# A change to a kernel

A Trainium2 kernel in raw Bass. Each change is traced through the code before it is run; then its result is given, and at the end why.

## The inputs

The reference program's inputs, by name, type and shape:

~~~text
L0_attn_values: float32 [8, 256, 128]
L0_attn_input_weights: float32 [128, 128]
L0_attn_output_weight: float32 [128, 128]
L0_ffn_centroids: float32 [8, 128]
L0_ffn_ln_g: float32 [8, 128]
L0_ffn_ln_b: float32 [8, 128]
L0_ffn_W1: float32 [8, 128, 512]
L0_ffn_b1: float32 [8, 512]
L0_ffn_W2: float32 [8, 512, 128]
L0_ffn_b2: float32 [8, 128]
~~~

## The kernel

This version passes the check below.

~~~python
import concourse.bass as bass
from concourse import mybir
from contextlib import ExitStack
ATTN_STD = (1.0, 2.0, 4.0, 8.0)
ATTN_OFFSET = (-1.0, -2.0, -4.0, -8.0)
def attention_moe_block(nc, x_d, wi_d, wo_d, cent_d, lng_d, lnb_d, w1_d, b1_d, w2_d, b2_d, toep_d, out_d):
    fp32, bf16, f16, i32 = mybir.dt.float32, mybir.dt.bfloat16, mybir.dt.float16, mybir.dt.int32
    u32 = mybir.dt.uint32
    ALU, ACT, AX = mybir.AluOpType, mybir.ActivationFunctionType, mybir.AxisListType
    P = 128
    B, L, D = x_d.shape
    E, _, F = w1_d.shape
    T = B * L
    NT = T // P
    FB = F // P
    CAP = NT + E - 1
    NG = len(ATTN_STD)
    HD = D // (2 * NG)
    HALF = NT // 2
    NB = HALF // 2
    EPS = 1e-5
    S = 64.0
    ROW = D + 4
    CE = D + E
    NR = 2 * E + FB * E
    REGION = T + P
    SPARE = CAP - NT
    NOWHERE = 2 * T
    GT = 4
    rows_dram = nc.dram_tensor("expert_rows", [E * REGION + SPARE * P, ROW], fp32, kind="Internal").ap()
    b2_dram = nc.dram_tensor("b2_parts", [3, E, D], bf16, kind="Internal").ap()
    x_view = x_d.rearrange("b l d -> (b l) d").rearrange("(t p) d -> p t d", p=P)
    out_rows = out_d.rearrange("b l d -> (b l) d")
    ctx = ExitStack()
    with ctx:
        def sb(name, shape, dt=fp32):
            return ctx.enter_context(nc.sbuf_tensor(name, shape, dt))
        def sem(name):
            return ctx.enter_context(nc.semaphore(name))
        bank = [ctx.enter_context(nc.psum_tensor(f"bank{i}", [P, 512], fp32)) for i in range(8)]
        ident = sb("ident", [P, P])
        ones_bf = sb("ones_bf", [P, P], bf16)
        before = sb("before", [P, P], bf16)
        tile_no = sb("tile_no", [1, CAP])
        tile_thr = sb("tile_thr", [P, NT])
        first_wt = sb("first_wt", [P, E])
        region0 = sb("region0", [P, E])
        pad = sb("pad", [P, SPARE, ROW])
        ones_e = sb("ones_e", [P, E])
        eps_t = sb("eps_t", [P, 4])
        cent = sb("cent", [E, D])
        small = sb("small", [NR, D])
        smallT = sb("smallT", [P, NR])
        centring = sb("centring", [P, CE])
        wi = sb("wi", [P, D])
        wo = sb("wo", [P, D])
        wxc = sb("wxc", [P, CE])
        woc = sb("woc", [P, CE])
        toep = sb("toep", [P, NG, 3 * P])
        w1 = sb("w1", [P, E, F])
        w1f = sb("w1f", [P, F])
        w1h = sb("w1h", [P, E * F], f16)
        w1l = sb("w1l", [P, E * F], f16)
        w2 = sb("w2", [P, E * FB * D])
        b1s = sb("b1s", [P, E * FB])
        b2 = sb("b2", [E, D])
        b2r = sb("b2r", [E, 2, D])
        b2e = sb("b2e", [E, 3, D], bf16)
        b2p = sb("b2p", [3, E * D], bf16)
        ones3 = sb("ones3", [3, P], bf16)
        gS = sb("gS", [P, E])
        x = sb("x", [P, NT, D])
        xT = sb("xT", [P, NT, P])
        v = sb("v", [P, NT, D])
        xc = sb("xc", [P, NT, E])
        att = sb("att", [P, 4, NB, D])
        attT = sb("attT", [P, 4, NB, P])
        st1 = sb("st1", [P, NT, 6])
        mv1 = sb("mv1", [P, NT, 2])
        rs1 = sb("rs1", [P, NT])
        sq_junk = sb("sq_junk", [P, D])
        ssq = sb("ssq", [P, NT])
        rso = sb("rso", [P, NT])
        x1 = sb("x1", [P, NT, ROW])
        st2 = sb("st2", [P, NT, 6])
        ocr = sb("ocr", [P, NT, E])
        lg = sb("lg", [P, NT, E])
        colsum = sb("colsum", [P, 1])
        csum = sb("csum", [E, 1])
        mx = sb("mx", [P, NT])
        key = sb("key", [P, NT, E])
        hot = sb("hot", [P, 4, 2 * GT + 1, E], bf16)
        base = sb("base", [P, 5, E])
        posf = sb("posf", [P, NT, E])
        pos = sb("pos", [P, NT], i32)
        free_i = sb("free_i", [1, E], i32)
        count = sb("count", [1, E])
        cmpt = sb("cmpt", [1, E, NT])
        ntile = sb("ntile", [1, E])
        tend = sb("tend", [1, E])
        skip = sb("skip", [1, E])
        past = sb("past", [1, CAP, E])
        jump = sb("jump", [1, CAP, E])
        ef = sb("ef", [1, CAP])
        rf = sb("rf", [1, CAP])
        etab = sb("etab", [1, CAP], i32)
        rtab = sb("rtab", [1, CAP], i32)
        xg = sb("xg", [P, CAP, ROW])
        xn = sb("xn", [P, 3, D])
        xh = sb("xh", [P, 2, P], f16)
        xl = sb("xl", [P, 2, P], f16)
        h = sb("h", [P, 3, FB, P])
        z = sb("z", [P, 2, D])
        st3 = sb("st3", [P, 2, 6])
        mv3 = sb("mv3", [P, 2, 2])
        sd3 = sb("sd3", [P, 2])
        rs3 = sb("rs3", [P, 2])
        nm3 = sb("nm3", [P, 2])
        zn = sb("zn", [P, 2, D])
        o = sb("o", [P, CAP, D])
        l_cent, l_small, l_wi, l_wo, l_toep = sem("l_cent"), sem("l_small"), sem("l_wi"), sem("l_wo"), sem("l_toep")
        l_x = [sem(f"l_x{q}") for q in range(4)]
        l_w1 = [sem(f"l_w1{q}") for q in range(2)]
        l_w2, l_b2 = sem("l_w2"), sem("l_b2")
        c_pool, c_dve, c_pad, p_b2, s_b2, l_b2p = (sem("c_pool"), sem("c_dve"), sem("c_pad"), sem("p_b2"), sem("s_b2"),
                                                   sem("l_b2p"))
        p_cent, p_wi, p_T, p_w, p_wo, p_woc, p_smallT = (sem("p_cent"), sem("p_wi"), sem("p_T"), sem("p_w"), sem("p_wo"),
                                                        sem("p_woc"), sem("p_smallT"))
        p_gS, p_w1f, p_w1h, p_w1l, p_b1, p_b1s = (sem("p_gS"), sem("p_w1f"), sem("p_w1h"), sem("p_w1l"),
                                                  sem("p_b1"), sem("p_b1s"))
        a_st, a_var, a_sd, a_rs = sem("a_st"), sem("a_var"), sem("a_sd"), sem("a_rs")
        a_T, a_Te, a_v, a_ve, a_c, a_ce = (sem("a_T"), sem("a_Te"), sem("a_v"), sem("a_ve"), sem("a_c"), sem("a_ce"))
        a_o, a_sq, a_osd, a_ors, a_x1, a_oc, a_oe = (sem("a_o"), sem("a_sq"), sem("a_osd"), sem("a_ors"),
                                                     sem("a_x1"), sem("a_oc"), sem("a_oe"))
        a_st2, a_var2, a_sd2, a_row, a_lg = sem("a_st2"), sem("a_var2"), sem("a_sd2"), sem("a_row"), sem("a_lg")
        s_rows, s_pad = sem("s_rows"), sem("s_pad")
        r_key, r_place, r_dve, r_hot, r_rank, r_pos, r_free, r_tab = (sem("r_key"), sem("r_place"), sem("r_dve"), sem("r_hot"), sem("r_rank"), sem("r_pos"),
                                                     sem("r_free"), sem("r_tab"))
        g_x = [sem(f"g_x{i}") for i in range(2)]
        s_out = sem("s_out")
        e_xn, e_xT, e_xh, e_xl, e_h1a, e_h1b, e_ha, e_hb = (
            sem("e_xn"), sem("e_xT"), sem("e_xh"), sem("e_xl"), sem("e_h1a"), sem("e_h1b"),
            sem("e_ha"), sem("e_hb"))
        e_nm = sem("e_nm")
        e_y, e_z, e_st, e_var, e_sd, e_rs, e_zn, e_o = (sem("e_y"), sem("e_z"), sem("e_st"), sem("e_var"),
                                                       sem("e_sd"), sem("e_rs"), sem("e_zn"), sem("e_o"))
        bT = [bank[0], bank[1]]
        bV = [bank[2], bank[3]]
        bC = [bank[4], bank[5]]
        bO = [bank[6], bank[7], bank[2], bank[3]]
        def pair(b):
            return b[:, 0:2 * CE].rearrange("p (t c) -> p t c", c=CE)
        rank = bank[0][:, 0:(GT + 1) * E].rearrange("p (t e) -> p t e", e=E)
        b1_ps = bank[4][:, 0:E * FB]
        psX = [bank[0], bank[1]]
        psHa = [bank[2], bank[3]]
        psHb = [bank[4], bank[5]]
        psY = [bank[6], bank[7]]
        def otiles(n):
            hf, qb, bp = n // 4, (n // 2) % 2, n % 2
            t0 = HALF * hf + qb + 4 * bp
            return t0, t0 + 2
        def gtiles(gr):
            t0 = HALF * (gr // 2) + gr % 2
            return slice(t0, t0 + 7, 2)
        def experts(engine):
            return nc.values_load_multi_w_load_instructions(
                etab[0:1, :], engines=(engine,), min_val=0, max_val=E - 1,
                skip_runtime_bounds_check_because="counts of 0 and more, bounded by the minimum with E - 1")[1]
        block = ctx.enter_context(nc.Block())
        @block.sync
        def _(sp):
            for q in range(4):
                sp.dma_start(x[:, 4 * q:4 * q + 4, :], x_view[:, 4 * q:4 * q + 4, :]).then_inc(l_x[q], 16)
            for q in range(2):
                sp.dma_start(w1[:, 4 * q:4 * q + 4, :], w1_d[4 * q:4 * q + 4].rearrange("e d f -> d e f"))\
                    .then_inc(l_w1[q], 16)
            sp.dma_start(w2[:, :].rearrange("p (e f d) -> p e f d", e=E, f=FB),
                         w2_d.rearrange("e (f p) d -> p e f d", p=P)).then_inc(l_w2, 16)
            sp.wait_ge(p_b2, 5)
            sp.dma_start(b2_dram.rearrange("k e d -> e k d"), b2e[:, :, :]).then_inc(s_b2, 16)
            sp.wait_ge(s_b2, 16)
            sp.dma_start(b2p[:, :], b2_dram.rearrange("k e d -> k (e d)")).then_inc(l_b2p, 16)
            sp.wait_ge(c_pad, 2)
            sp.dma_start(rows_dram[E * REGION:E * REGION + SPARE * P, :].rearrange("(s p) c -> p s c", p=P),
                         pad[:, :, :]).then_inc(s_pad, 16)
            sp.wait_ge(r_free, 1)
            for e in range(E):
                row = sp.value_load(free_i[0:1, e:e + 1], min_val=e * REGION, max_val=e * REGION + T)
                sp.dma_start(rows_dram[bass.ds(row, P), :], pad[:, 0, :]).then_inc(s_pad, 16)
            sp.wait_ge(r_tab, 2)
            sp.wait_ge(s_rows, 16 * NT)
            sp.wait_ge(s_pad, 16 * (E + 1))
            for j in range(CAP):
                row = sp.value_load(rtab[0:1, j:j + 1], min_val=0, max_val=E * REGION + SPARE * P - P)
                if j >= 2:
                    sp.wait_ge(g_x[j % 2], 16 * (j // 2))
                sp.dma_start(xg[:, j, :], rows_dram[bass.ds(row, P), :]).then_inc(g_x[j % 2], 16)
        @block.gpsimd
        def _(pool):
            g = nc.gpsimd
            g.memset(ident[:, :], 0.0).then_inc(c_pool, 1)
            g.memset(before[:, :], 1.0).then_inc(c_pool, 1)
            pool.wait_ge(c_pool, 2)
            g.affine_select(out=ident[:, :], in_=ident[:, :], compare_op=ALU.not_equal, fill=1.0, base=0,
                            pattern=[[-1, P]], channel_multiplier=1).then_inc(c_pool, 1)
            g.affine_select(out=before[:, :], in_=before[:, :], compare_op=ALU.is_gt, fill=0.0, base=0,
                            pattern=[[1, P]], channel_multiplier=-1).then_inc(c_pool, 1)
            g.iota(tile_no[:, :], pattern=[[1, CAP]], base=0, channel_multiplier=0,
                   allow_small_or_imprecise_dtypes=True).then_inc(c_pool, 1)
            g.iota(tile_thr[:, :], pattern=[[P, NT]], base=0, channel_multiplier=0,
                   allow_small_or_imprecise_dtypes=True).then_inc(c_pool, 1)
            g.iota(first_wt[:, :], pattern=[[-1, E]], base=E, channel_multiplier=0,
                   allow_small_or_imprecise_dtypes=True).then_inc(c_pool, 1)
            g.iota(region0[:, :], pattern=[[REGION, E]], base=0, channel_multiplier=0,
                   allow_small_or_imprecise_dtypes=True).then_inc(c_pool, 1)
            g.iota(x1[:, :, ROW - 1].bitcast(i32), pattern=[[P, NT]], base=0, channel_multiplier=1)\
                .then_inc(c_pool, 1)
            g.memset(pad[:, :, 0:ROW - 1], 0.0).then_inc(c_pad, 1)
            g.iota(pad[:, :, ROW - 1].bitcast(i32), pattern=[[0, SPARE]], base=NOWHERE, channel_multiplier=0)\
                .then_inc(c_pad, 1)
            pool.wait_ge(l_b2, 16)
            g.tensor_scalar(b2r[:, 0, :], b2[:, :], S, 1.0, ALU.mult, ALU.mult).then_inc(p_b2, 1)
            pool.wait_ge(p_b2, 1)
            g.tensor_copy(b2e[:, 0, :], b2r[:, 0, :]).then_inc(p_b2, 1)
            pool.wait_ge(p_b2, 2)
            g.tensor_tensor(b2r[:, 1, :], b2r[:, 0, :], b2e[:, 0, :], ALU.subtract).then_inc(p_b2, 1)
            pool.wait_ge(p_b2, 3)
            g.tensor_copy(b2e[:, 1, :], b2r[:, 1, :]).then_inc(p_b2, 1)
            pool.wait_ge(p_b2, 4)
            g.tensor_tensor(b2e[:, 2, :], b2r[:, 1, :], b2e[:, 1, :], ALU.subtract).then_inc(p_b2, 1)
            pool.wait_ge(p_gS, 1)
            for e in range(E):
                if e % 4 == 0:
                    pool.wait_ge(l_w1[e // 4], 16)
                if e:
                    pool.wait_ge(p_w1l, e)
                cols = slice(e * F, (e + 1) * F)
                g.tensor_scalar(w1f[:, :], w1[:, e, :], gS[:, e:e + 1], 1.0, ALU.mult, ALU.mult).then_inc(p_w1f, 1)
                pool.wait_ge(p_w1f, e + 1)
                pool.wait_ge(p_w1h, e + 1)
                g.tensor_tensor(w1l[:, cols], w1f[:, :], w1h[:, cols], ALU.subtract).then_inc(p_w1l, 1)
            for gr in range(4):
                pool.wait_ge(a_row, gr + 1)
                pool.wait_ge(r_pos, gr + 1)
                for k, t in enumerate(range(NT)[gtiles(gr)]):
                    g.indirect_dma_start(
                        out=rows_dram, out_offset=bass.IndirectOffsetOnAxis(
                            ap=pos[:, 4 * gr + k:4 * gr + k + 1].bitcast(u32), axis=0),
                        in_=x1[:, t, :], in_offset=None).then_inc(s_rows, 16)
            for j in range(CAP):
                pool.wait_ge(e_zn, j + 1)
                g.tensor_tensor(o[:, j, :], zn[:, j % 2, :], xg[:, j, 0:D], ALU.add).then_inc(e_o, 1)
                pool.wait_ge(e_o, j + 1)
                g.indirect_dma_start(out=out_rows, out_offset=bass.IndirectOffsetOnAxis(
                                         ap=xg[:, j, ROW - 1:ROW].bitcast(u32), axis=0),
                                     in_=o[:, j, :], in_offset=None, bounds_check=T - 1, oob_is_err=False)\
                    .then_inc(s_out, 16)
            pool.wait_ge(s_out, 16 * CAP)
        @block.scalar
        def _(act):
            s = nc.scalar
            act.dma_start(cent[:, :], cent_d).then_inc(l_cent, 16)
            act.dma_start(wi[:, :], wi_d).then_inc(l_wi, 16)
            act.dma_start(wo[:, :], wo_d).then_inc(l_wo, 16)
            act.dma_start(toep[:, :, :], toep_d.rearrange("p (g c) -> p g c", g=NG)).then_inc(l_toep, 16)
            act.dma_start(small[0:E, :], lng_d).then_inc(l_small, 16)
            act.dma_start(small[E:2 * E, :], lnb_d).then_inc(l_small, 16)
            act.dma_start(small[2 * E:NR, :], b1_d.rearrange("e (f p) -> (e f) p", p=P)).then_inc(l_small, 16)
            act.dma_start(b2[:, :], b2_d).then_inc(l_b2, 16)
            act.wait_ge(c_dve, 4)
            s.activation(sq_junk[:, 0:1], eps_t[:, 0:1], ACT.Sqrt, bias=eps_t[:, 0:1])
            def evac_T(n):
                dst = xT[:, 4 * n:4 * n + 4, :] if n < 4 else attT[:, n - 4, :, :]
                act.wait_ge(a_T, n + 1)
                s.activation(dst, bT[n % 2][:, :].rearrange("p (t c) -> p t c", c=P), ACT.Copy).then_inc(a_Te, 1)
            def sd_1(q):
                act.wait_ge(a_var, 4 * q + 4)
                s.activation(rs1[:, 4 * q:4 * q + 4], mv1[:, 4 * q:4 * q + 4, 1], ACT.Sqrt, bias=eps_t[:, 0:1])\
                    .then_inc(a_sd, 1)
            def evac_C(c):
                act.wait_ge(a_c, c + 1)
                s.activation(att[:, c, :, :], bC[c % 2][:, :].rearrange("p (b d) -> p b d", d=D), ACT.Copy)\
                    .then_inc(a_ce, 1)
            def o_stats(n):
                act.wait_ge(a_o, n + 1)
                for k, t in enumerate(otiles(n)):
                    if 2 * n + k:
                        act.wait_ge(a_sq, 2 * n + k)
                    s.activation(sq_junk[:, :], pair(bO[n % 4])[:, k, 0:D], ACT.Square, accum_out=ssq[:, t:t + 1])\
                        .then_inc(a_sq, 1)
                t0, t1 = otiles(n)
                act.wait_ge(a_sq, 2 * n + 2)
                s.activation(rso[:, t0:t1 + 1:2], ssq[:, t0:t1 + 1:2], ACT.Sqrt, bias=eps_t[:, 0:1], scale=1.0 / D)\
                    .then_inc(a_osd, 1)
            def sd_2(gr):
                t0 = HALF * (gr // 2) + gr % 2
                act.wait_ge(a_var2, 4 * gr + 4)
                var = x1[:, t0:t0 + 7:2, D + 1]
                s.activation(x1[:, t0:t0 + 7:2, D + 2], var, ACT.Sqrt, bias=eps_t[:, 1:2], scale=1.0 / S ** 2)\
                    .then_inc(a_sd2, 1)
                s.activation(x1[:, t0:t0 + 7:2, D + 1], var, ACT.Sqrt, bias=eps_t[:, 2:3], scale=1.0 + EPS)\
                    .then_inc(a_sd2, 1)
            def w1_high(e):
                act.wait_ge(l_w1[e // 4], 16)
                act.wait_ge(p_gS, 1)
                s.activation(w1h[:, e * F:(e + 1) * F], w1[:, e, :], ACT.Copy, scale=gS[:, e:e + 1])\
                    .then_inc(p_w1h, 1)
            evac_T(0)
            sd_1(0)
            evac_T(1)
            sd_1(1)
            evac_T(2)
            sd_1(2)
            evac_T(3)
            sd_1(3)
            evac_C(0)
            evac_C(1)
            for e in range(2):
                w1_high(e)
            evac_T(4)
            evac_T(5)
            evac_C(2)
            evac_C(3)
            evac_T(6)
            evac_T(7)
            for n in range(8):
                o_stats(n)
                if n < 6:
                    w1_high(2 + n)
                if n in (2, 4, 6):
                    sd_2(n // 2 - 1)
            sd_2(3)
            def high(j):
                act.wait_ge(e_xT, j + 1)
                if j >= 2:
                    act.wait_ge(e_h1b, j - 1)
                s.activation(xh[:, j % 2, :], psX[j % 2][:, 0:P], ACT.Copy).then_inc(e_xh, 1)
            def hidden_a(j):
                act.wait_ge(e_h1a, j + 1)
                if j >= 3:
                    act.wait_ge(e_y, j - 2)
                for f in range(3):
                    last = s.activation(h[:, j % 3, f, :], psHa[j % 2][:, f * P:(f + 1) * P], ACT.Relu,
                                        bias=b1s[:, bass.ds(expert[j] * FB + f, 1)])
                last.then_inc(e_ha, 1)
            def sd_3(j):
                act.wait_ge(e_var, j + 1)
                s.activation(sd3[:, j % 2:j % 2 + 1], mv3[:, j % 2, 1:2], ACT.Sqrt, bias=eps_t[:, 3:4])\
                    .then_inc(e_sd, 1)
            def normalised(j):
                act.wait_ge(e_nm, j + 1)
                if j >= 2:
                    act.wait_ge(e_o, j - 1)
                s.activation(zn[:, j % 2, :], z[:, j % 2, :], ACT.Identity, scale=rs3[:, j % 2:j % 2 + 1],
                             bias=nm3[:, j % 2:j % 2 + 1]).then_inc(e_zn, 1)
            act.wait_ge(r_tab, 1)
            expert = experts(mybir.EngineType.Activation)
            act.wait_ge(p_b1s, 1)
            high(0)
            for j in range(CAP + 4):
                if 1 <= j <= CAP:
                    hidden_a(j - 1)
                if j + 1 < CAP:
                    high(j + 1)
                if 4 <= j:
                    normalised(j - 4)
                if 3 <= j < CAP + 3:
                    sd_3(j - 3)
        @block.vector
        def _(dve):
            d = nc.vector
            for k, value in enumerate((EPS, EPS / S ** 2, EPS ** 2, EPS * S ** 2)):
                d.memset(eps_t[:, k:k + 1], value).then_inc(c_dve, 1)
            d.memset(ones3[:, :], 1.0).then_inc(c_dve, 1)
            d.memset(ones_bf[:, :], 1.0).then_inc(c_dve, 1)
            d.memset(ones_e[:, :], 1.0).then_inc(c_dve, 1)
            d.memset(hot[:, :, :], 0.0).then_inc(c_dve, 1)
            def x_stats(q):
                dve.wait_ge(l_x[q], 16)
                for t in range(4 * q, 4 * q + 4):
                    d.bn_stats(st1[:, t, :], x[:, t, :]).then_inc(a_st, 1)
                for t in range(4 * q, 4 * q + 4):
                    dve.wait_ge(a_st, t + 1)
                    d.bn_aggr(mv1[:, t, :], st1[:, t, :]).then_inc(a_var, 1)
            def x_rstd(q):
                dve.wait_ge(a_sd, q + 1)
                d.reciprocal(rs1[:, 4 * q:4 * q + 4], rs1[:, 4 * q:4 * q + 4]).then_inc(a_rs, 1)
            dve.wait_ge(l_cent, 16)
            d.reduce_sum(csum[:, :], cent[:, :], AX.X).then_inc(p_cent, 1)
            dve.wait_ge(l_wi, 16)
            d.reduce_sum(colsum[:, :], wi[:, :], AX.X).then_inc(p_wi, 1)
            dve.wait_ge(p_cent, 1)
            d.tensor_scalar(csum[:, :], csum[:, :], -1.0 / D, None, ALU.mult).then_inc(p_cent, 1)
            dve.wait_ge(p_wi, 1)
            d.tensor_scalar(colsum[:, :], colsum[:, :], -1.0 / D, None, ALU.mult).then_inc(p_wi, 1)
            dve.wait_ge(p_cent, 2)
            d.tensor_scalar(cent[:, :], cent[:, :], csum[:, 0:1], None, ALU.add).then_inc(p_cent, 1)
            dve.wait_ge(p_wi, 2)
            d.tensor_scalar(wi[:, :], wi[:, :], colsum[:, 0:1], None, ALU.add).then_inc(p_wi, 1)
            dve.wait_ge(c_pool, 3)
            d.tensor_scalar(centring[:, 0:D], ident[:, :], -1.0 / D, None, ALU.add).then_inc(p_wo, 1)
            dve.wait_ge(p_T, 1)
            d.tensor_copy(wxc[:, D:CE], bank[7][:, 0:E]).then_inc(p_w, 1)
            d.tensor_copy(centring[:, D:CE], bank[7][:, 0:E]).then_inc(p_wo, 1)
            dve.wait_ge(p_T, 2)
            d.tensor_copy(wxc[:, 0:D], bank[6][:, 0:P]).then_inc(p_w, 1)
            def other_parameters():
                dve.wait_ge(p_T, 3)
                d.tensor_copy(woc[:, :], bank[5][:, 0:CE]).then_inc(p_woc, 1)
                dve.wait_ge(p_T, 4)
                d.tensor_copy(smallT[:, :], bank[4][:, 0:NR]).then_inc(p_smallT, 1)
                dve.wait_ge(p_smallT, 1)
                d.tensor_scalar(gS[:, :], smallT[:, 0:E], S, None, ALU.mult).then_inc(p_gS, 1)
            def values(n):
                dve.wait_ge(a_v, n + 1)
                t0 = 2 * n
                if n % 2 == 0:
                    dve.wait_ge(a_rs, n // 2 + 1)
                src = pair(bV[n % 2])
                d.tensor_tensor(v[:, t0:t0 + 2, :], src[:, :, 0:D],
                                rs1[:, t0:t0 + 2].unsqueeze(2).broadcast_to([P, 2, D]), ALU.mult)
                d.tensor_copy(xc[:, t0:t0 + 2, :], src[:, :, D:CE]).then_inc(a_ve, 1)
            def row_rstd(gr):
                t0 = HALF * (gr // 2) + gr % 2
                dve.wait_ge(a_sd2, 2 * gr + 2)
                d.reciprocal(x1[:, t0:t0 + 7:2, D + 1:D + 3], x1[:, t0:t0 + 7:2, D + 1:D + 3]).then_inc(a_row, 1)
            def over_e(a):
                return a.unsqueeze(2).broadcast_to([P, GT, E])
            def over_t(a):
                return a.unsqueeze(1).broadcast_to([P, GT, E])
            def choose(gr, step):
                logit, k, m = lg[:, gtiles(gr), :], key[:, 4 * gr:4 * gr + 4, :], mx[:, 4 * gr:4 * gr + 4]
                if step:
                    dve.wait_ge(r_key, 4 * gr + step)
                if step == 0:
                    dve.wait_ge(a_lg, 2 * gr + 2)
                    d.reduce_max(m, logit, AX.X).then_inc(r_key, 1)
                elif step == 1:
                    d.tensor_tensor(k, logit, over_e(m), ALU.is_equal).then_inc(r_key, 1)
                elif step == 2:
                    d.tensor_tensor(k, k, over_t(first_wt[:, :]), ALU.mult).then_inc(r_key, 1)
                elif step == 3:
                    d.reduce_max(m, k, AX.X).then_inc(r_key, 1)
                else:
                    d.tensor_tensor(hot[:, gr, GT:2 * GT, :], k, over_e(m), ALU.is_equal).then_inc(r_hot, 1)
            def place(gr, step):
                f, m = posf[:, 4 * gr:4 * gr + 4, :], mx[:, 4 * gr:4 * gr + 4]
                if step >= 2:
                    dve.wait_ge(r_place, 4 * gr + step)
                if step == 0:
                    dve.wait_ge(r_rank, gr + 1)
                    if gr:
                        dve.wait_ge(r_place, 4 * gr - 2)
                    d.tensor_tensor(f, rank[:, 0:GT, :], over_t(base[:, gr, :]), ALU.add).then_inc(r_place, 1)
                elif step == 1:
                    d.tensor_tensor(base[:, gr + 1, :], rank[:, GT, :], base[:, gr, :], ALU.add).then_inc(r_place, 1)
                elif step == 2:
                    d.tensor_tensor(f, f, hot[:, gr, GT:2 * GT, :], ALU.mult).then_inc(r_place, 1)
                elif step == 3:
                    d.reduce_sum(m, f, AX.X).then_inc(r_place, 1)
                else:
                    d.tensor_copy(pos[:, 4 * gr:4 * gr + 4], m).then_inc(r_pos, 1)
            def no_route(step):
                pass
            def residual(n, route):
                t0, t1 = otiles(n)
                two = slice(t0, t1 + 1, 2)
                dve.wait_ge(a_osd, n + 1)
                d.reciprocal(rso[:, two], rso[:, two]).then_inc(a_ors, 1)
                route(0)
                dve.wait_ge(a_ors, n + 1)
                src = pair(bO[n % 4])
                d.tensor_tensor(ocr[:, two, :], src[:, :, D:CE], rso[:, two].unsqueeze(2).broadcast_to([P, 2, E]),
                                ALU.mult).then_inc(a_oe, 1)
                for k, t in enumerate((t0, t1)):
                    d.scalar_tensor_tensor(x1[:, t, 0:D], src[:, k, 0:D], rso[:, t:t + 1], x[:, t, :],
                                           ALU.mult, ALU.add).then_inc(a_x1, 1)
                    route(1 + k)
                dve.wait_ge(a_oe, n + 1)
                d.tensor_tensor(lg[:, two, :], ocr[:, two, :], xc[:, two, :], ALU.add).then_inc(a_lg, 1)
                for k, t in enumerate((t0, t1)):
                    dve.wait_ge(a_x1, 2 * n + k + 1)
                    d.bn_stats(st2[:, t, :], x1[:, t, 0:D]).then_inc(a_st2, 1)
                    route(3 + k)
                for k, t in enumerate((t0, t1)):
                    dve.wait_ge(a_st2, 2 * n + k + 1)
                    d.bn_aggr(x1[:, t, D:D + 2], st2[:, t, :]).then_inc(a_var2, 1)
            x_stats(0)
            x_rstd(0)
            x_stats(1)
            values(0)
            values(1)
            x_rstd(1)
            values(2)
            values(3)
            x_stats(2)
            other_parameters()
            x_stats(3)
            x_rstd(2)
            x_rstd(3)
            for n in range(4, 8):
                values(n)
            dve.wait_ge(c_pool, 9)
            dve.wait_ge(c_dve, 8)
            d.tensor_copy(base[:, 0, :], region0[:, :]).then_inc(r_dve, 1)
            dve.wait_ge(r_dve, 1)
            residual(0, no_route)
            residual(1, no_route)
            for gr in range(3):
                residual(2 * gr + 2, lambda step: choose(gr, step))
                row_rstd(gr)
                residual(2 * gr + 3, lambda step: place(gr, step))
            for step in range(5):
                choose(3, step)
            row_rstd(3)
            for step in range(5):
                place(3, step)
            links = [1]
            def link(ins):
                links[0] += 1
                ins.then_inc(r_dve, 1)
                dve.wait_ge(r_dve, links[0])
            d.tensor_copy(free_i[:, :], base[0:1, 4, :]).then_inc(r_free, 1)
            link(d.tensor_tensor(count[:, :], base[0:1, 4, :], region0[0:1, :], ALU.subtract))
            link(d.tensor_tensor(cmpt[:, :, :], count[:, :].unsqueeze(2).broadcast_to([1, E, NT]),
                                 tile_thr[0:1, :].unsqueeze(1).broadcast_to([1, E, NT]), ALU.is_gt))
            link(d.reduce_sum(ntile[:, :], cmpt[:, :, :], AX.X))
            link(d.tensor_tensor_scan(tend[:, :], ones_e[0:1, :], ntile[:, :], 0.0, ALU.mult, ALU.add))
            link(d.tensor_tensor(past[:, :, :], tend[:, :].unsqueeze(1).broadcast_to([1, CAP, E]),
                                 tile_no[:, :].unsqueeze(2).broadcast_to([1, CAP, E]), ALU.is_le))
            link(d.reduce_sum(ef[:, :], past[:, :, :], AX.X))
            d.tensor_scalar(etab[:, :], ef[:, :], float(E - 1), None, ALU.min).then_inc(r_tab, 1)
            link(d.tensor_scalar(skip[:, :], ntile[:, :], -float(P), float(REGION), ALU.mult, ALU.add))
            link(d.tensor_tensor(jump[:, :, :], past[:, :, :], skip[:, :].unsqueeze(1).broadcast_to([1, CAP, E]),
                                 ALU.mult))
            link(d.reduce_sum(rf[:, :], jump[:, :, :], AX.X))
            d.scalar_tensor_tensor(rtab[:, :], tile_no[:, :], float(P), rf[:, :], ALU.mult, ALU.add)\
                .then_inc(r_tab, 1)
            dve.wait_ge(p_b1, E)
            link(d.tensor_tensor(b1s[:, :], b1_ps, smallT[:, 2 * E:NR], ALU.add))
            d.tensor_scalar(b1s[:, :], b1s[:, :], S, None, ALU.mult).then_inc(p_b1s, 1)
            def norm(j):
                dve.wait_ge(g_x[j % 2], 16 * (j // 2 + 1))
                if j >= 3:
                    dve.wait_ge(e_xT, j - 2)
                d.tensor_scalar(xn[:, j % 3, :], xg[:, j, 0:D], xg[:, j, D:D + 1], xg[:, j, D + 1:D + 2],
                                ALU.subtract, ALU.mult).then_inc(e_xn, 1)
            def low(j):
                dve.wait_ge(e_xh, j + 1)
                d.tensor_tensor(xl[:, j % 2, :], psX[j % 2][:, 0:P], xh[:, j % 2, :], ALU.subtract)\
                    .then_inc(e_xl, 1)
            def hidden_b(j):
                dve.wait_ge(e_h1b, j + 1)
                if j >= 3:
                    dve.wait_ge(e_y, j - 2)
                d.tensor_scalar(h[:, j % 3, 3, :], psHb[j % 2][:, 0:P], b1s[:, bass.ds(expert[j] * FB + 3, 1)], 0.0,
                                ALU.add, ALU.max).then_inc(e_hb, 1)
            def output_sum(j):
                dve.wait_ge(e_y, j + 1)
                if j >= 2:
                    dve.wait_ge(e_zn, j - 1)
                d.scalar_tensor_tensor(z[:, j % 2, :], xg[:, j, 0:D], xg[:, j, D + 2:D + 3], psY[j % 2][:, 0:D],
                                       ALU.mult, ALU.add).then_inc(e_z, 1)
            def output_stats(j):
                dve.wait_ge(e_z, j + 1)
                d.bn_stats(st3[:, j % 2, :], z[:, j % 2, :]).then_inc(e_st, 1)
            def output_var(j):
                dve.wait_ge(e_st, j + 1)
                d.bn_aggr(mv3[:, j % 2, :], st3[:, j % 2, :]).then_inc(e_var, 1)
            def output_rstd(j):
                dve.wait_ge(e_sd, j + 1)
                d.reciprocal(rs3[:, j % 2:j % 2 + 1], sd3[:, j % 2:j % 2 + 1]).then_inc(e_rs, 1)
            def output_shift(j):
                dve.wait_ge(e_rs, j + 1)
                d.tensor_scalar(nm3[:, j % 2:j % 2 + 1], mv3[:, j % 2, 0:1], rs3[:, j % 2:j % 2 + 1], -1.0,
                                ALU.mult, ALU.mult).then_inc(e_nm, 1)
            dve.wait_ge(r_tab, 1)
            expert = experts(mybir.EngineType.DVE)
            norm(0)
            norm(1)
            low(0)
            for j in range(CAP + 4):
                if j >= 4:
                    output_rstd(j - 4)
                if 3 <= j < CAP + 3:
                    output_sum(j - 3)
                if j >= 4:
                    output_shift(j - 4)
                if j + 2 < CAP:
                    norm(j + 2)
                if 3 <= j < CAP + 3:
                    output_stats(j - 3)
                if 1 <= j <= CAP:
                    hidden_b(j - 1)
                if 3 <= j < CAP + 3:
                    output_var(j - 3)
                if j + 1 < CAP:
                    low(j + 1)
        @block.tensor
        def _(pe):
            t_ = nc.tensor
            def transposes(n, src, done):
                if n >= 2:
                    pe.wait_ge(a_Te, n - 1)
                for k in range(4):
                    last = t_.transpose(bT[n % 2][:, k * P:(k + 1) * P], src[k], ident[:, :])
                last.then_inc(done, 1)
            def x_T(q):
                pe.wait_ge(l_x[q], 16)
                transposes(q, [x[:, 4 * q + k, :] for k in range(4)], a_T)
            def att_T(n):
                pe.wait_ge(a_ce, n - 3)
                transposes(n, [att[:, n - 4, k, :] for k in range(4)], a_T)
            def project_x(n):
                if n % 2 == 0:
                    pe.wait_ge(a_Te, n // 2 + 1)
                if n >= 2:
                    pe.wait_ge(a_ve, n - 1)
                for k in range(2):
                    last = t_.matmul(pair(bV[n % 2])[:, k, :], xT[:, 2 * n + k, :], wxc[:, :], start=True, stop=True)
                last.then_inc(a_v, 1)
            def attend(c):
                hf, qb = c // 2, c % 2
                if c >= 1:
                    pe.wait_ge(a_ce, c - 1)
                dst = bC[c % 2][:, :].rearrange("p (b u g i) -> p b u g i", b=NB, u=2, g=NG)
                val = v[:, HALF * hf:HALF * (hf + 1), :].rearrange("p (b k) (u g i) -> p k b u g i", k=2, u=2, g=NG)
                for g in range(NG):
                    for kb in range(2):
                        off = P * (1 - kb + qb)
                        last = t_.matmul(dst[:, :, :, g, :], toep[:, g, off:off + P], val[:, kb, :, :, g, :],
                                         start=(kb == 0), stop=(kb == 1))
                last.then_inc(a_c, 1)
            def project_o(n):
                if n % 2 == 0:
                    pe.wait_ge(a_Te, n // 2 + 5)
                if n >= 4:
                    pe.wait_ge(a_x1, 2 * (n - 3))
                    pe.wait_ge(a_oe, n - 3)
                elif n >= 2:
                    pe.wait_ge(a_ve, 8)
                for k in range(2):
                    last = t_.matmul(pair(bO[n % 4])[:, k, :], attT[:, n // 2, 2 * (n % 2) + k, :], woc[:, :],
                                     start=True, stop=True)
                last.then_inc(a_o, 1)
            def ln_b_w1(e):
                if e == 0:
                    pe.wait_ge(a_ce, 4)
                    pe.wait_ge(p_smallT, 1)
                pe.wait_ge(l_w1[e // 4], 16)
                for f in range(FB):
                    last = t_.matmul(b1_ps[:, e * FB + f:e * FB + f + 1], w1[:, e, f * P:(f + 1) * P],
                                     smallT[:, E + e:E + e + 1], start=True, stop=True)
                last.then_inc(p_b1, 1)
            pe.wait_ge(c_pool, 3)
            x_T(0)
            pe.wait_ge(p_cent, 3)
            t_.transpose(bank[7][:, 0:E], cent[:, :], ident[0:E, 0:E]).then_inc(p_T, 1)
            pe.wait_ge(p_wi, 3)
            t_.transpose(bank[6][:, 0:P], wi[:, :], ident[:, :]).then_inc(p_T, 1)
            x_T(1)
            pe.wait_ge(p_wo, 2)
            pe.wait_ge(l_wo, 16)
            t_.matmul(bank[5][:, 0:CE], wo[:, :], centring[:, :], start=True, stop=True).then_inc(p_T, 1)
            pe.wait_ge(p_w, 2)
            for n in range(4):
                project_x(n)
            pe.wait_ge(l_small, 48)
            t_.transpose(bank[4][:, 0:NR], small[:, :], ident[0:NR, 0:NR]).then_inc(p_T, 1)
            x_T(2)
            x_T(3)
            pe.wait_ge(l_toep, 16)
            pe.wait_ge(a_ve, 4)
            pe.wait_ge(p_woc, 1)
            pe.wait_ge(p_smallT, 1)
            attend(0)
            attend(1)
            for n in range(4, 8):
                project_x(n)
            att_T(4)
            att_T(5)
            pe.wait_ge(a_ve, 8)
            attend(2)
            attend(3)
            att_T(6)
            att_T(7)
            def ranks(gr):
                pe.wait_ge(r_hot, gr + 1)
                if gr:
                    pe.wait_ge(r_pos, gr)
                else:
                    pe.wait_ge(c_pool, 4)
                    pe.wait_ge(c_dve, 8)
                    pe.wait_ge(a_Te, 8)
                for k in range(GT, 0, -1):
                    t_.matmul(rank[:, :, :], ones_bf[:, :], hot[:, gr, GT - k:2 * GT + 1 - k, :],
                              start=(k == GT), stop=False)
                t_.matmul(rank[:, :, :], before[:, :], hot[:, gr, GT:2 * GT + 1, :], start=False, stop=True)\
                    .then_inc(r_rank, 1)
            for n in range(8):
                project_o(n)
                if n in (4, 6):
                    ranks(n // 2 - 2)
                ln_b_w1(n)
            ranks(2)
            ranks(3)
            def input_T(j):
                pe.wait_ge(e_xn, j + 1)
                if j >= 2:
                    pe.wait_ge(e_xl, j - 1)
                t_.transpose(psX[j % 2][:, 0:P], xn[:, j % 3, :], ident[:, :]).then_inc(e_xT, 1)
            def up(j, f):
                if f == 0:
                    pe.wait_ge(e_xl, j + 1)
                    if j >= 2:
                        pe.wait_ge(e_ha, j - 1)
                        pe.wait_ge(e_hb, j - 1)
                dst = (psHa[j % 2][:, f * P:(f + 1) * P] if f < 3 else psHb[j % 2][:, 0:P])
                cols = bass.ds(expert[j] * F + f * P, P)
                t_.matmul(dst, w1h[:, cols], xh[:, j % 2, :], start=True, stop=False)
                t_.matmul(dst, w1h[:, cols], xl[:, j % 2, :], start=False, stop=False)
                last = t_.matmul(dst, w1l[:, cols], xh[:, j % 2, :], start=False, stop=True)
                if f >= 2:
                    last.then_inc((e_h1a, e_h1b)[f - 2], 1)
            def down(j, f):
                y = psY[j % 2][:, 0:D]
                if f == 0:
                    pe.wait_ge(e_ha, j + 1)
                    pe.wait_ge(e_hb, j + 1)
                    if j >= 2:
                        pe.wait_ge(e_z, j - 1)
                    t_.matmul(y, ones3[:, :], b2p[:, bass.ds(expert[j] * D, D)], start=True, stop=False)
                last = t_.matmul(y, h[:, j % 3, f, :], w2[:, bass.ds(expert[j] * (FB * D) + f * D, D)],
                                 start=False, stop=(f == FB - 1))
                if f == FB - 1:
                    last.then_inc(e_y, 1)
            pe.wait_ge(r_tab, 1)
            expert = experts(mybir.EngineType.PE)
            pe.wait_ge(p_w1l, E)
            pe.wait_ge(l_w2, 16)
            pe.wait_ge(l_b2p, 16)
            input_T(0)
            for j in range(CAP + 2):
                if j + 1 < CAP:
                    input_T(j + 1)
                for f in range(FB):
                    if j < CAP:
                        up(j, f)
                    if j >= 2:
                        down(j - 2, f)
_INS = ['L0_attn_values', 'L0_attn_input_weights', 'L0_attn_output_weight', 'L0_ffn_centroids', 'L0_ffn_ln_g',
        'L0_ffn_ln_b', 'L0_ffn_W1', 'L0_ffn_b1', 'L0_ffn_W2', 'L0_ffn_b2']
def toeplitz_table(np):
    dist = (np.arange(128)[:, None] - np.arange(384)[None, :] + 128).astype(np.float32)
    parts = []
    for std, off in zip(ATTN_STD, ATTN_OFFSET):
        std, off = np.float32(std), np.float32(off)
        norm = np.float32(1.0 / (float(std) * np.sqrt(2.0 * np.pi)))
        parts.append(norm * np.exp(np.float32(-0.5) * ((dist - off) / std) ** 2))
    return np.stack(parts, 1).reshape(128, -1).astype(np.float32)
def kernel(**inputs):
    import numpy as _np
    import concourse.bacc as _bacc
    from concourse import mybir as _mybir
    from concourse.bass_utils import run_bass_kernel_spmd as _run
    nc = _bacc.Bacc("TRN2", target_bir_lowering=False, num_devices=1)
    arrays, args = {}, []
    for name in _INS:
        a = _np.ascontiguousarray(inputs[name])
        arrays[f"in_{name}_dram"] = a
        args.append(nc.dram_tensor(f"in_{name}_dram", a.shape, _mybir.dt.from_np(a.dtype), kind="ExternalInput").ap())
    table = toeplitz_table(_np)
    arrays["in_toeplitz_dram"] = table
    args.append(nc.dram_tensor("in_toeplitz_dram", table.shape, _mybir.dt.float32, kind="ExternalInput").ap())
    shape = inputs['L0_attn_values'].shape
    args.append(nc.dram_tensor("out_0_dram", shape, _mybir.dt.float32, kind="ExternalOutput").ap())
    attention_moe_block(nc, *args)
    r = _run(nc, [arrays], core_ids=[0])
    return r.results[0]["out_0_dram"]
~~~

## The check

Each version is built for the chip and then run in the instruction-level simulator with its race detector on. The run must end, and the outputs must be finite and agree with the reference within bounds. A version can fail by a data race, a semaphore race, a deadlock, NaN or inf, wrong values, a read of memory that it has not written, or a refusal by the build. The simulator fills memory that was never written with NaN and refuses most reads of bytes that still belong to an earlier tile.

## Change 1, to the kernel above

~~~diff
--- before.py
+++ after.py
@@ -79,10 +79,11 @@
         mv1 = sb("mv1", [P, NT, 2])
         rs1 = sb("rs1", [P, NT])
         sq_junk = sb("sq_junk", [P, D])
+        sq_junk2 = sb("sq_junk2", [P, D])
+        ssq2 = sb("ssq2", [P, NT])
         ssq = sb("ssq", [P, NT])
         rso = sb("rso", [P, NT])
         x1 = sb("x1", [P, NT, ROW])
-        st2 = sb("st2", [P, NT, 6])
         ocr = sb("ocr", [P, NT, E])
         lg = sb("lg", [P, NT, E])
         colsum = sb("colsum", [P, 1])
@@ -128,11 +129,11 @@
                                                         sem("p_woc"), sem("p_smallT"))
         p_gS, p_w1f, p_w1h, p_w1l, p_b1, p_b1s = (sem("p_gS"), sem("p_w1f"), sem("p_w1h"), sem("p_w1l"),
                                                   sem("p_b1"), sem("p_b1s"))
-        a_st, a_var, a_sd, a_rs = sem("a_st"), sem("a_var"), sem("a_sd"), sem("a_rs")
+        a_mean, a_st, a_var, a_sd, a_rs = sem("a_mean"), sem("a_st"), sem("a_var"), sem("a_sd"), sem("a_rs")
         a_T, a_Te, a_v, a_ve, a_c, a_ce = (sem("a_T"), sem("a_Te"), sem("a_v"), sem("a_ve"), sem("a_c"), sem("a_ce"))
         a_o, a_sq, a_osd, a_ors, a_x1, a_oc, a_oe = (sem("a_o"), sem("a_sq"), sem("a_osd"), sem("a_ors"),
                                                      sem("a_x1"), sem("a_oc"), sem("a_oe"))
-        a_st2, a_var2, a_sd2, a_row, a_lg = sem("a_st2"), sem("a_var2"), sem("a_sd2"), sem("a_row"), sem("a_lg")
+        a_var2, a_sd2, a_row, a_lg = sem("a_var2"), sem("a_sd2"), sem("a_row"), sem("a_lg")
         s_rows, s_pad = sem("s_rows"), sem("s_pad")
         r_key, r_place, r_dve, r_hot, r_rank, r_pos, r_free, r_tab = (sem("r_key"), sem("r_place"), sem("r_dve"), sem("r_hot"), sem("r_rank"), sem("r_pos"),
                                                      sem("r_free"), sem("r_tab"))
@@ -170,8 +171,18 @@
         block = ctx.enter_context(nc.Block())
         @block.sync
         def _(sp):
-            for q in range(4):
+            def load_x(q):
                 sp.dma_start(x[:, 4 * q:4 * q + 4, :], x_view[:, 4 * q:4 * q + 4, :]).then_inc(l_x[q], 16)
+            load_x(0)
+            sp.dma_start(wi[:, :], wi_d).then_inc(l_wi, 16)
+            load_x(1)
+            sp.dma_start(toep[:, :, :], toep_d.rearrange("p (g c) -> p g c", g=NG)).then_inc(l_toep, 16)
+            load_x(2)
+            sp.dma_start(small[0:E, :], lng_d).then_inc(l_small, 16)
+            sp.dma_start(small[E:2 * E, :], lnb_d).then_inc(l_small, 16)
+            sp.dma_start(small[2 * E:NR, :], b1_d.rearrange("e (f p) -> (e f) p", p=P)).then_inc(l_small, 16)
+            load_x(3)
+            sp.dma_start(b2[:, :], b2_d).then_inc(l_b2, 16)
             for q in range(2):
                 sp.dma_start(w1[:, 4 * q:4 * q + 4, :], w1_d[4 * q:4 * q + 4].rearrange("e d f -> d e f"))\
                     .then_inc(l_w1[q], 16)
@@ -241,6 +252,7 @@
                 pool.wait_ge(p_w1h, e + 1)
                 g.tensor_tensor(w1l[:, cols], w1f[:, :], w1h[:, cols], ALU.subtract).then_inc(p_w1l, 1)
             for gr in range(4):
+                pool.wait_ge(a_mean, 4)
                 pool.wait_ge(a_row, gr + 1)
                 pool.wait_ge(r_pos, gr + 1)
                 for k, t in enumerate(range(NT)[gtiles(gr)]):
@@ -261,13 +273,7 @@
         def _(act):
             s = nc.scalar
             act.dma_start(cent[:, :], cent_d).then_inc(l_cent, 16)
-            act.dma_start(wi[:, :], wi_d).then_inc(l_wi, 16)
             act.dma_start(wo[:, :], wo_d).then_inc(l_wo, 16)
-            act.dma_start(toep[:, :, :], toep_d.rearrange("p (g c) -> p g c", g=NG)).then_inc(l_toep, 16)
-            act.dma_start(small[0:E, :], lng_d).then_inc(l_small, 16)
-            act.dma_start(small[E:2 * E, :], lnb_d).then_inc(l_small, 16)
-            act.dma_start(small[2 * E:NR, :], b1_d.rearrange("e (f p) -> (e f) p", p=P)).then_inc(l_small, 16)
-            act.dma_start(b2[:, :], b2_d).then_inc(l_b2, 16)
             act.wait_ge(c_dve, 4)
             s.activation(sq_junk[:, 0:1], eps_t[:, 0:1], ACT.Sqrt, bias=eps_t[:, 0:1])
             def evac_T(n):
@@ -293,13 +299,20 @@
                 act.wait_ge(a_sq, 2 * n + 2)
                 s.activation(rso[:, t0:t1 + 1:2], ssq[:, t0:t1 + 1:2], ACT.Sqrt, bias=eps_t[:, 0:1], scale=1.0 / D)\
                     .then_inc(a_osd, 1)
+            def x1_var(n):
+                act.wait_ge(a_x1, 2 * n + 2)
+                for k, t in enumerate(otiles(n)):
+                    if 2 * n + k:
+                        act.wait_ge(a_var2, 2 * n + k)
+                    s.activation(sq_junk2[:, :], x1[:, t, 0:D], ACT.Square, bias=mv1[:, t, 0:1], scale=-1.0,
+                                 accum_out=ssq2[:, t:t + 1]).then_inc(a_var2, 1)
             def sd_2(gr):
                 t0 = HALF * (gr // 2) + gr % 2
                 act.wait_ge(a_var2, 4 * gr + 4)
-                var = x1[:, t0:t0 + 7:2, D + 1]
-                s.activation(x1[:, t0:t0 + 7:2, D + 2], var, ACT.Sqrt, bias=eps_t[:, 1:2], scale=1.0 / S ** 2)\
+                var = ssq2[:, t0:t0 + 7:2]
+                s.activation(x1[:, t0:t0 + 7:2, D + 2], var, ACT.Sqrt, bias=eps_t[:, 1:2], scale=1.0 / (D * S ** 2))\
                     .then_inc(a_sd2, 1)
-                s.activation(x1[:, t0:t0 + 7:2, D + 1], var, ACT.Sqrt, bias=eps_t[:, 2:3], scale=1.0 + EPS)\
+                s.activation(x1[:, t0:t0 + 7:2, D + 1], var, ACT.Sqrt, bias=eps_t[:, 2:3], scale=(1.0 + EPS) / D)\
                     .then_inc(a_sd2, 1)
             def w1_high(e):
                 act.wait_ge(l_w1[e // 4], 16)
@@ -314,22 +327,29 @@
             sd_1(2)
             evac_T(3)
             sd_1(3)
-            evac_C(0)
-            evac_C(1)
             for e in range(2):
                 w1_high(e)
+            evac_C(0)
+            for e in range(2, 4):
+                w1_high(e)
+            evac_C(1)
             evac_T(4)
             evac_T(5)
+            for e in range(4, 6):
+                w1_high(e)
             evac_C(2)
             evac_C(3)
             evac_T(6)
             evac_T(7)
             for n in range(8):
                 o_stats(n)
-                if n < 6:
-                    w1_high(2 + n)
+                if n < 2:
+                    w1_high(6 + n)
+                if n:
+                    x1_var(n - 1)
                 if n in (2, 4, 6):
                     sd_2(n // 2 - 1)
+            x1_var(7)
             sd_2(3)
             def high(j):
                 act.wait_ge(e_xT, j + 1)
@@ -376,26 +396,33 @@
             d.memset(ones_bf[:, :], 1.0).then_inc(c_dve, 1)
             d.memset(ones_e[:, :], 1.0).then_inc(c_dve, 1)
             d.memset(hot[:, :, :], 0.0).then_inc(c_dve, 1)
-            def x_stats(q):
-                dve.wait_ge(l_x[q], 16)
-                for t in range(4 * q, 4 * q + 4):
-                    d.bn_stats(st1[:, t, :], x[:, t, :]).then_inc(a_st, 1)
+            def x_rstd(q):
+                dve.wait_ge(a_sd, q + 1)
+                d.reciprocal(rs1[:, 4 * q:4 * q + 4], rs1[:, 4 * q:4 * q + 4]).then_inc(a_rs, 1)
+                dve.wait_ge(a_var, 4 * q + 4)
+                d.tensor_copy(x1[:, 4 * q:4 * q + 4, D], mv1[:, 4 * q:4 * q + 4, 0]).then_inc(a_mean, 1)
+            def x_stat(t):
+                if t % 4 == 0:
+                    dve.wait_ge(l_x[t // 4], 16)
+                d.bn_stats(st1[:, t, :], x[:, t, :]).then_inc(a_st, 1)
+            def x_var(q):
                 for t in range(4 * q, 4 * q + 4):
                     dve.wait_ge(a_st, t + 1)
                     d.bn_aggr(mv1[:, t, :], st1[:, t, :]).then_inc(a_var, 1)
-            def x_rstd(q):
-                dve.wait_ge(a_sd, q + 1)
-                d.reciprocal(rs1[:, 4 * q:4 * q + 4], rs1[:, 4 * q:4 * q + 4]).then_inc(a_rs, 1)
             dve.wait_ge(l_cent, 16)
             d.reduce_sum(csum[:, :], cent[:, :], AX.X).then_inc(p_cent, 1)
+            x_stat(0)
+            dve.wait_ge(p_cent, 1)
+            d.tensor_scalar(csum[:, :], csum[:, :], -1.0 / D, None, ALU.mult).then_inc(p_cent, 1)
+            x_stat(1)
+            dve.wait_ge(p_cent, 2)
+            d.tensor_scalar(cent[:, :], cent[:, :], csum[:, 0:1], None, ALU.add).then_inc(p_cent, 1)
             dve.wait_ge(l_wi, 16)
             d.reduce_sum(colsum[:, :], wi[:, :], AX.X).then_inc(p_wi, 1)
-            dve.wait_ge(p_cent, 1)
-            d.tensor_scalar(csum[:, :], csum[:, :], -1.0 / D, None, ALU.mult).then_inc(p_cent, 1)
+            x_stat(2)
             dve.wait_ge(p_wi, 1)
             d.tensor_scalar(colsum[:, :], colsum[:, :], -1.0 / D, None, ALU.mult).then_inc(p_wi, 1)
-            dve.wait_ge(p_cent, 2)
-            d.tensor_scalar(cent[:, :], cent[:, :], csum[:, 0:1], None, ALU.add).then_inc(p_cent, 1)
+            x_stat(3)
             dve.wait_ge(p_wi, 2)
             d.tensor_scalar(wi[:, :], wi[:, :], colsum[:, 0:1], None, ALU.add).then_inc(p_wi, 1)
             dve.wait_ge(c_pool, 3)
@@ -471,31 +498,30 @@
                 route(0)
                 dve.wait_ge(a_ors, n + 1)
                 src = pair(bO[n % 4])
+                route(1)
                 d.tensor_tensor(ocr[:, two, :], src[:, :, D:CE], rso[:, two].unsqueeze(2).broadcast_to([P, 2, E]),
                                 ALU.mult).then_inc(a_oe, 1)
                 for k, t in enumerate((t0, t1)):
                     d.scalar_tensor_tensor(x1[:, t, 0:D], src[:, k, 0:D], rso[:, t:t + 1], x[:, t, :],
                                            ALU.mult, ALU.add).then_inc(a_x1, 1)
-                    route(1 + k)
+                    route(2 + k)
                 dve.wait_ge(a_oe, n + 1)
                 d.tensor_tensor(lg[:, two, :], ocr[:, two, :], xc[:, two, :], ALU.add).then_inc(a_lg, 1)
-                for k, t in enumerate((t0, t1)):
-                    dve.wait_ge(a_x1, 2 * n + k + 1)
-                    d.bn_stats(st2[:, t, :], x1[:, t, 0:D]).then_inc(a_st2, 1)
-                    route(3 + k)
-                for k, t in enumerate((t0, t1)):
-                    dve.wait_ge(a_st2, 2 * n + k + 1)
-                    d.bn_aggr(x1[:, t, D:D + 2], st2[:, t, :]).then_inc(a_var2, 1)
-            x_stats(0)
+                route(4)
+            def x_stats(q):
+                for t in range(4 * q, 4 * q + 4):
+                    x_stat(t)
+                x_var(q)
+            x_var(0)
+            x_stats(1)
             x_rstd(0)
-            x_stats(1)
             values(0)
             values(1)
             x_rstd(1)
             values(2)
             values(3)
+            other_parameters()
             x_stats(2)
-            other_parameters()
             x_stats(3)
             x_rstd(2)
             x_rstd(3)
@@ -702,9 +728,10 @@
                 project_o(n)
                 if n in (4, 6):
                     ranks(n // 2 - 2)
-                ln_b_w1(n)
             ranks(2)
             ranks(3)
+            for e in range(E):
+                ln_b_w1(e)
             def input_T(j):
                 pe.wait_ge(e_xn, j + 1)
                 if j >= 2:
~~~

### Trace

1. The diff, in order.
 - Buffers: `sq_junk2` [P, D] and `ssq2` [P, NT] are added; `st2` goes.
 - Semaphores: `a_mean` is added; `a_st2` goes.
 - SP queue: loads of `wi`, `toep`, `small` (three), `b2` move here from ACT, between the `x` loads.
 - Pool: `pool.wait_ge(a_mean, 4)` before the scatters.
 - ACT: `x1_var(n)` is added; `sd_2` reads `ssq2` with scales divided by D; `w1_high` calls move.
 - DVE: `x_stats` is split into `x_stat` and `x_var`; `x_rstd` also copies means into `x1[.., D]`; early ops interleave; `residual` loses bn_stats/bn_aggr and its `a_x1` waits; `route` calls move; `other_parameters` moves before `x_stats(2)`.
 - PE: `ln_b_w1` moves behind `ranks(3)`.

2. Names and space. `st2` and `a_st2` have no remaining use. Space grows by 512+64-384 = 192 bytes per partition. With NT=16, E=8, F=512 and CAP=23 the buffers sum to roughly 165 KiB, far from the limit. `x_stats` is defined after `residual` but before its first call.

3. Loads. Each moved DMA keeps its target and its semaphore. `l_small` gets 3x16, and PE waits for 48, the full sum, so finishing order does not matter. No SP wait precedes them (`p_b2` comes later). `l_wi` 16 is awaited before `reduce_sum(colsum)`, and `l_b2` 16 by Pool.

4. DVE preamble. The Trainium skill says that the DVE's per-op DRAIN does not make a same-engine read-after-write safe, so each pair here needs a wait or an explicit drain. `csum`: reduce gives `p_cent`=1, scaling waits 1, the add waits 2. `colsum` does the same on `p_wi`. `x_stat(0)` waits `l_x[0]`; stats 1 to 3 follow it. `x_var(0)` waits `a_st` 1..4, and the increments come in t order. For t=4, `x_stat` waits `l_x[1]`. All covered.

5. `x_rstd(q)` order. For q=0 the DVE has run `x_var(0)` and `x_stats(1)`; ACT's `sd_1(0)` needs `a_var` 4 and `a_T` 1. `a_sd` 1 arrives. The copy of `mv1[.., 0]` waits `a_var` 4, so the data is complete. `values(0)` needs `a_rs` 1, `values(2)` needs 2, and `x_rstd(1)` stands before it. `x_rstd(2)` waits `a_sd` 3, which needs `evac_T(2)`, hence `x_T(2)`, behind only `project_x(3)` (`a_ve` 2) and `l_small`. No cycle.

6. Does the copy into `x1[.., D]` race with Pool's iota into `x1[.., ROW - 1]`, given that it precedes `dve.wait_ge(c_pool, 9)`? ROW-1 is D+3: different bytes in each row. The earlier code already had ACT write even tiles while DVE wrote odd tiles of the same buffer, interleaved in the same way. Disjoint elements, so no conflict.

7. `w1_high` moves. Order is 0,1; 2,3; 4,5; then 6 and 7 in the n=0 and n=1 trips: each expert once, in order, so `p_w1h >= e+1` still means expert e. Before `evac_C(0)` it needs `p_gS`, given in `other_parameters`, which needs `p_T` 3 and 4. PE reaches both before `attend(0)`, and neither needs an ACT action after `sd_1(3)`.

8. ACT against DVE in the residual phase. `x1_var(0)` runs in trip n=1 and waits `a_x1` 2, from `residual(0)`, which needs `a_osd` 1. In trip n=2, `x1_var(1)` takes `a_var2` to 4, then `sd_2(0)` waits 4. `row_rstd(0)` waits `a_sd2` 2 after `residual(2)`, and ACT passed it in trip 2. Trip 3 needs `a_x1` 6, from `residual(2)`, whose route has no PE wait. Trip 4: `o_stats(4)` waits `a_o` 5; `project_o(4)` waits `a_x1` 2. `x1_var(3)` waits `a_x1` 8 from `residual(3)`, whose `place(0)` needs `r_rank` 1; PE issues `ranks(0)` after `project_o(4)`, with `r_hot` 1 from `residual(2)`.

9. Later trips. `residual(5)` needs `r_rank` 2, after `project_o(6)`, which needs `a_x1` 6 and `a_oe` 3: available. ACT trip 6 needs `a_o` 7 and `a_x1` 12, then `sd_2(2)` waits 12. `row_rstd(2)` follows `residual(6)`, needing only `a_osd` 7 from the same trip's start. `residual(7)` needs `a_osd` 8 and `r_rank` 3, behind `project_o(7)` (`a_x1` 8) and `r_hot` 3. `x1_var(7)` gives `a_var2`=16 and `sd_2(3)` closes. No loop.

10. Operands of `x1_var`. `mv1[:, t, 0:1]` is complete because ACT waited `a_var` 16 in `sd_1(3)`. `sq_junk2` is serialised by waits on 2n+k. `ssq2` is written for `otiles` {0,2},{4,6} before group 0 reads tiles 0,2,4,6; n=2,3 give 1,3,5,7 for group 1. The bias is a [P,1] SBUF fp32 pointer, a form the Trainium skill page "ScalarE: Activation LUTs" gives for ACTIVATE.

11. Is the value right? Square(-x1 + mean x) summed over D is D times the variance if mean(x1) = mean(x). `woc` columns 0:D are wo.T times (I - 1/D), so the added term has zero row mean up to fp32 rounding; `ssq` already relied on that. The scales 1/(D*S^2) and (1+EPS)/D restore the former arguments. Column D holds the mean that `norm` subtracts.

12. Removed DVE waits on `a_x1` and `a_st2`. DVE now reads no x1 data columns. Scatter reads `x1[:, t, :]` after `a_row`, which follows `a_sd2`, `a_var2`, then ACT's `a_x1` wait of 2n+2; column D is covered by `a_mean` 4. `row_rstd` touches only D+1 and D+2, both written by ACT and awaited at 2gr+2.

13. Route calls. They are 0, 1, 2, 3, 4, once each. `choose` steps wait `r_key` 4gr+step; `place` step 2 waits 4gr+2, both additions done. Step 0 of the next group waits 4gr-2, the previous base. `hot` is read by `place` after `r_rank`, which follows `r_hot`.

14. `ln_b_w1` writes bank 4 after `a_ce` 4. The next writer is `up(0, 3)` on bank 4, which waits `e_xl` 1, issued by DVE after the linked read of `b1_ps` has completed. DVE waits `p_b1` 8 only after the table work, while PE's `ranks(3)` needs just `r_hot` 4 and `r_pos` 3. No conflict on the bank and no cycle.

15. Weighing: no fault was found. The riskiest new access is the DMA's read of `x1`, now filled by DVE means and ACT deviations; `a_mean` 4 together with the chain behind `a_row` closes it. The forecast is a pass, with small doubt left for the many moved instructions.

Verdict before the run: it passes the check (chance of passing: 92 in 100).

### Result

The version passed the check.

## Why change 1 passed

A near version failed with a data race:

~~~text
RaceCondition: Single-core race (core 0)
READ(mv1) without proper synchronization with prior op WRITE(mv1) which is DVE instruction #23, but this READ is only synchronized with DVE instructions through #18.
Prior Instruction I-1755 : DVE BNStatsAggregate wait:S[a_st]>=1 out=[dt.float32@mv1_set:[[32, 128], [1, 2]]] in=[dt.float32@st1_set:[[96, 128], [1, 6]]]  update:S[a_var]++1
Current Instruction I-1762 : DVE TensorCopy out=[dt.float32@x1_set+128:[[2112, 128], [132, 4]]] in=[dt.float32@mv1_set:[[32, 128], [2, 4]]]  update:S[a_mean]++1
~~~

From that version to this one:

~~~diff
--- before.py
+++ after.py
@@ -400,4 +400,6 @@
                 dve.wait_ge(a_sd, q + 1)
                 d.reciprocal(rs1[:, 4 * q:4 * q + 4], rs1[:, 4 * q:4 * q + 4]).then_inc(a_rs, 1)
+                dve.wait_ge(a_var, 4 * q + 4)
+                d.tensor_copy(x1[:, 4 * q:4 * q + 4, D], mv1[:, 4 * q:4 * q + 4, 0]).then_inc(a_mean, 1)
             def x_stat(t):
                 if t % 4 == 0:
@@ -408,5 +410,4 @@
                     dve.wait_ge(a_st, t + 1)
                     d.bn_aggr(mv1[:, t, :], st1[:, t, :]).then_inc(a_var, 1)
-                d.tensor_copy(x1[:, 4 * q:4 * q + 4, D], mv1[:, 4 * q:4 * q + 4, 0]).then_inc(a_mean, 1)
             dve.wait_ge(l_cent, 16)
             d.reduce_sum(csum[:, :], cent[:, :], AX.X).then_inc(p_cent, 1)
~~~

The easiest place to break is the new mean copy on the DVE. `d.tensor_copy(x1[:, 4 * q:4 * q + 4, D], mv1[:, 4 * q:4 * q + 4, 0])` reads what four `bn_aggr` instructions wrote on the same engine. The near version issued that copy at the end of `x_var`, directly after the loop and with no wait on `a_var`.

The message shows this. `READ(mv1)` by the copy, I-1762, is not ordered after `WRITE(mv1)` by DVE instruction #23, I-1755, because it is synchronised only through #18. The aggregate's `a_st` wait orders its own input, not its output.

Here the copy stands in `x_rstd`, behind `dve.wait_ge(a_var, 4 * q + 4)`. The four increments of each quarter come from those aggregates, so all four have finished. `dve.wait_ge(a_sd, q + 1)` before it gives the same order, since `sd_1(q)` waits for `a_var` at `4 * q + 4` before it increments `a_sd`. The scatter is ordered after the copies by `pool.wait_ge(a_mean, 4)`.

The deciding rule is in the message, and the VectorE page of the Trainium skill agrees: the drain does not make a same-engine read-after-write safe. It measured stale reads between consecutive ops, so on a chip the last of the four aggregates is the likely victim (not run).

The trace in hindsight. The forecast was right. Step 5 decided it: "The copy of mv1[.., 0] waits a_var 4, so the data is complete"; step 4 had cited the rule. Step 15 ranked the scatter's read of `x1` as the riskiest access, and that one is closed as well.

Step 1 places all the moved loads "between the x loads"; that of `b2` stands after the last of them, `load_x(3)`, which changes nothing for its wait.

Step 2: "roughly 165 KiB" recounts to about 159 KiB; the limit is still far off.

Step 5: "behind only project_x(3) (a_ve 2) and l_small" is false. `x_T(2)` also waits for `l_x[2]` at 16 and for `a_Te` at 1, and earlier PE waits such as `p_wo` and `p_w` stand in front of it. None of them closes a cycle.

The pass settles, for the simulator, the step 7 to 9 question of a cycle and the step 11 question of values.

To carry over. When a copy or other reader is added behind a loop of DVE writes to the same tile, check that a wait or an explicit drain orders it after the last writer, directly or through another engine's wait; DVE program order is not enough.
